# A change to a kernel

A Trainium2 kernel in raw Bass. Each change is traced through the code before it is run; then its result is given, and at the end why.

## The inputs

The reference program's inputs, by name, type and shape:

~~~text
L0_attn_x: float32 [2, 512, 256]
L0_attn_w_qkv: float32 [256, 768]
L0_attn_w_out: float32 [256, 256]
L0_attn_q_gamma: float32 [16]
L0_attn_k_gamma: float32 [16]
L0_ffn_w_gate: float32 [256, 1024]
L0_ffn_w_up: float32 [256, 1024]
L0_ffn_w_down: float32 [1024, 256]
L0_c: float32 [2, 256]
L0_wmod: float32 [256, 1536]
L1_attn_in_proj_w: float32 [512, 256]
L1_attn_gate_proj_w: float32 [512, 256]
L1_attn_out_proj_w: float32 [256, 512]
L1_attn_conv_weight: float32 [512, 4]
L1_attn_conv_bias: float32 [512]
L1_attn_dt_w: float32 [8, 64]
L1_attn_dt_b: float32 [8]
L1_attn_A_log: float32 [8, 64]
L1_attn_B: float32 [8, 64]
L1_attn_C: float32 [8, 64]
L1_attn_D: float32 [8, 64]
L1_ffn_W1: float32 [1024, 256]
L1_ffn_W2: float32 [256, 1024]
L1_ffn_W3: float32 [1024, 256]
L1_c: float32 [2, 256]
L1_wmod: float32 [256, 1536]
~~~

## The kernel

This version passes the check below. Parts that the changes do not touch are left out, as marked.

~~~python
from contextlib import ExitStack
import numpy as np
import concourse.bass as bass
from concourse import mybir
F32 = mybir.dt.float32
R32 = mybir.dt.float32r
I32 = mybir.dt.int32
BF16 = mybir.dt.bfloat16
ALU = mybir.AluOpType
ACT = mybir.ActivationFunctionType
AX = mybir.AxisListType
P = 128
NB, SEQ, D = 2, 512, 256
TT = SEQ // P
DC = D // P
NH, HD = 16, 16
HALF = HD // 2
# ... lines 18 to 20 left out
INNER = 512
KC = INNER // P
SH, SHD = 8, 64
TAPS = 4
SLOT = 64
SHIFT = 3 * HD
HPG = 4
NG = NB * NH // HPG
GPB = NH // HPG
RING = 7
LN_EPS, RMS_EPS = 1e-5, 1e-6
# ... lines 32 to 34 left out
C_ID = 0
C_HAD = C_ID + P
C_MASK = C_HAD + P
C_COS = C_MASK + SEQ
C_SIN = C_COS + TT * HD
# ... lines 40 to 84 stand in the diff
    s += [("ln", 2, 0), ("proj", 0), ("y", 1, 1), ("had",), ("dt", 0), ("ln", 2, 1), ("proj", 1), ("spread", 0), ("dt", 1)]
    s += [("y", 2, 0), ("spread", 1), ("ln", 3, 0)]
    s += gu(3, 0, 0, 4) + [("y", 2, 1)] + gu(3, 0, 4, 7) + [("ln", 3, 1)] + gu(3, 0, 7, 8)
    s += gu(3, 1, 0, 5) + [("y", 3, 0)] + gu(3, 1, 5, 8) + [("y", 3, 1)]
    return s
def products(stage):
# ... lines 91 to 98 stand in the diff
        return [(n, stage[1], j) for j in range(2) for n in ("qT", "kT")]
    if k in ("modT", "mx", "st", "maxT", "oN", "dt"):
        return [stage]
    if k == "pv":
        return []
    if k == "aT":
        return [("aT", stage[1], c) for c in range(DC)]
# ... lines 106 to 116 left out
def adaln_blocks(nc, x, wqkv, wout, gammas, wgu0, wdn0, wmod, cT, wproj, woutp, chan, dtw, dtb, wgu1, w2t, consts, spread_sel, out):
# ... lines 118 to 122 left out
    with ExitStack() as ctx:
        cursor = [(nc.sbuf_base + 31) // 32 * 32]
        def at(name, shape, dt=F32):
            n = int(np.prod(shape[1:])) * (2 if dt == BF16 else 4)
            t = nc.alloc_sbuf_tensor_at(name, shape, dt, offset=cursor[0])
            cursor[0] += (n + 31) // 32 * 32
            return t
        cst = at("cst", [P, C_END])
        sel = at("sel", [P, KC, P], R32)
# ... lines 132 to 135 left out
        neg_a = at("neg_a", [P, KC])
        dtw_s = at("dtw_s", [P, KC, SH])
        dtb_s = at("dtb_s", [SH, 1])
        c_s = at("c_s", [P, 2, DC, NB])
        silu_c = at("silu_c", [P, 2, DC, NB])
        modT = at("modT", [P, 2, 4, DC, NB])
        gates = at("gates", [P, 2, 2, NB, D])
        stats = at("stats", [P, TT, 6])
# ... lines 144 to 152 stand in the diff
        wout_s = at("wout_s", [P, DC, D])
# ... lines 154 to 161 stand in the diff
        hf = at("hf", [P, DC, SEQ])
        yt = at("yt", [P, 2, D])
        area = cursor[0]
        qkp = at("qkp", [P, TT, 2, NH, SLOT], R32)
# ... lines 166 to 174 stand in the diff
        PTc = at("PTc", [P, HPG, SEQ // 2])
        oT = at("oT", [P, SEQ])
        junk = at("junk", [P, 3, SEQ], BF16)
# ... lines 178 to 194 stand in the diff
        pj_hi = at("pj_hi", [P, KC, 2, DC, P], R32)
        pj_lo = at("pj_lo", [P, KC, 2, DC, P], R32)
        wdn_s = at("wdn_s", [P, FC, D])
        woutp_s = at("woutp_s", [P, KC, D])
        w2a = at("w2a", [P, FC, D])
        hidden_at = cursor[0]
        H = at("H", [P, NB, FC, SEQ])
# ... lines 202 to 213 left out
        cursor[0] = hidden_at + NB * FC * SEQ * 4
# ... lines 215 to 227 left out
        ident = cst[:, C_ID:C_ID + P]
# ... lines 229 to 235 left out
        def sem(name):
            return ctx.enter_context(nc.semaphore(name))
        bank_full = [sem(f"bank_full{i}") for i in range(RING)]
        bank_free = [sem(f"bank_free{i}") for i in range(RING)]
        x_in = [sem(f"x_in{b}") for b in range(NB)]
        wq_in, cst_in, wout_in = sem("wq_in"), sem("cst_in"), sem("wout_in")
        wmod_in = [sem("wmod_in0"), sem("wmod_in1")]
        c_in, gam_in, chan_in, sel_in = sem("c_in"), sem("gam_in"), sem("chan_in"), sem("sel_in")
        stage_in = [sem("stage_in0"), sem("stage_in1")]
        wdn_in, woutp_in, w2_in = sem("wdn_in"), sem("woutp_in"), sem("w2_in")
# ... lines 246 to 258 stand in the diff
        conv_begun, xc_done = sem("conv_begun"), sem("xc_done")
        sp_e_done, sp_l_done, dts_done = sem("sp_e_done"), sem("sp_l_done"), sem("dts_done")
        decay_done, skip_done, y_done, comb_done = (
            sem("decay_done"), sem("skip_done"), sem("y_done"), sem("comb_done"))
        w2_mixed = sem("w2_mixed")
        sel_done, rope_done = sem("sel_done"), sem("rope_done")
        def ps(u):
            return bank[place[u][0]]
# ... lines 267 to 269 left out
        def filled(eng, u):
            eng.wait_ge(bank_full[place[u][0]], place[u][1] + 1)
        def read(eng, u):
            eng.wait_ge(bank_free[place[u][0]], place[u][1] + 1)
# ... lines 274 to 277 left out
        def free(ins, u):
            ins.then_inc(bank_free[place[u][0]], 1)
        block = ctx.enter_context(nc.Block())
        NCONST = 5
        @block.sync
        def _(sp):
            xv = x.rearrange("(b t p) d -> b p t d", b=NB, p=P)
            ov = out.rearrange("(b t p) d -> b p t d", b=NB, p=P)
            sp.dma_start(X[:, 0:TT, :], xv[0]).then_inc(x_in[0], 16)
            sp.dma_start(c_s[:], cT).then_inc(c_in, 16)
            sp.dma_start(cst[:], consts).then_inc(cst_in, 16)
            sp.dma_start(wmod_s[:, 0], wmod[:, 0]).then_inc(wmod_in[0], 16)
            sp.dma_start(wq_raw[:], wqkv).then_inc(wq_in, 16)
            sp.dma_start(gam[:], gammas).then_inc(gam_in, 16)
            sp.dma_start(wmod_s[:, 1], wmod[:, 1]).then_inc(wmod_in[1], 16)
            sp.dma_start(X[:, TT:2 * TT, :], xv[1]).then_inc(x_in[1], 16)
# ... lines 294 to 313 stand in the diff
            sp.dma_start(wdn_s[:], wdn0).then_inc(wdn_in, 16)
            sp.wait_ge(x_done, 4)
            sp.dma_start(woutp_s[:], woutp).then_inc(woutp_in, 16)
            sp.dma_start(w2a[:], w2t).then_inc(w2_in, 16)
            for i in range(6, 10):
                stage_load(i)
            for b in range(NB):
                for i in range(TT // 2):
                    sp.wait_ge(x_done, 2 * (2 * 3 + b) + i + 1)
                    sp.dma_start(ov[b][:, 2 * i:2 * i + 2, :], X[:, TT * b + 2 * i:TT * b + 2 * i + 2, :]).then_inc(out_done, 16)
            sp.wait_ge(out_done, 16 * TT)
        @block.gpsimd
        def _(pool):
            g = nc.gpsimd
            chain = [0]
            def link(ins):
                chain[0] += 1
# ... lines 331 to 346 stand in the diff
                    j = i % 4 if i < 4 else i - 6
                    hi_t, lo_t = (gua_hi, gua_lo) if j < 2 else (gub_hi, gub_lo)
                    j = j % 2
                else:
                    hi_t, lo_t, j = pj_hi, pj_lo, i - 4
                pool.wait_ge(stage_in[i % 2], 16 * (i // 2 + 1))
                link(g.tensor_copy(hi_t[:, 2 * j:2 * j + 2], half))
                g.tensor_tensor(lo_t[:, 2 * j:2 * j + 2], half, hi_t[:, 2 * j:2 * j + 2].bitcast(F32), ALU.subtract).then_inc(stage_split, 1)
# ... lines 355 to 364 left out
            def comb(b, k):
                n = KC * b + k
                pool.wait_ge(y_done, n + 1)
                read(pool, ("gt", b, k))
                g.tensor_tensor(gt[b][:, k], yv[:, k % 2], gt[b][:, k], ALU.mult).then_inc(comb_done, 1)
            g.memset(vp[:, :, :, :, HD:32], 0.0).then_inc(pool_consts, 1)
            g.memset(qkp[:, :, :, :, SHIFT:SLOT].bitcast(F32), 0.0).then_inc(pool_consts, 1)
            g.memset(KT[:].bitcast(F32), 0.0).then_inc(pool_consts, 1)
            pool.wait_ge(pool_consts, 3)
            g.memset(vp[:, :, :, :, HD:HD + 1], 1.0).then_inc(pool_consts, 1)
# ... lines 375 to 392 stand in the diff
                    split_stage(3)
            split_stage(4)
            split_stage(5)
# ... lines 396 to 419 left out
        def _(act):
            a = nc.scalar
            chain = [0]
            def link(ins):
                chain[0] += 1
                ins.then_inc(act_chain, 1)
                act.wait_ge(act_chain, chain[0])
            def ln(n, b):
                i, l, k = 2 * n + b, n // 2, 2 * (n % 2)
                read(act, ("modT", l))
                if i:
                    act.wait_ge(h_done, i)
                if n:
                    h_used(act, n - 1, b)
                for c in range(DC):
                    u = ("ln", n, b, c)
                    filled(act, u)
                    sh, sc = modT[:, l, k, c, b:b + 1], modT[:, l, k + 1, c, b:b + 1]
                    a.activation(hf[:, c], ps(u)[:], ACT.Identity, bias=sh, scale=sc)
                    free(a.activation(h_hi[:, b, c], ps(u)[:], ACT.Identity, bias=sh, scale=sc), u)
            def qkv_in(n):
# ... lines 441 to 475 stand in the diff
                for i in range((4, 4, 2)[s]):
                    u = ("st", gr, s, i)
                    filled(act, u)
# ... lines 479 to 482 left out
                    free(a.activation(dst, src, ACT.Exp), u)
            def aT_out(b):
                if b:
                    filled(act, ("y", 0, b - 1, 1))
                for c in range(DC):
                    u = ("aT", b, c)
                    filled(act, u)
                    free(a.copy(aT[:, c], ps(u)[:]), u)
# ... lines 491 to 537 left out
            def spread(b):
# ... lines 539 to 541 left out
                for k in range(KC):
                    n = KC * b + k
                    u = ("spread", b, k)
                    filled(act, u)
# ... lines 546 to 548 left out
                    a.activation(skip[:, k % 2], xc[b][:, k], ACT.Copy, scale=ch[:, k, S_D:S_D + 1]).then_inc(skip_done, 1)
            act.wait_ge(c_in, 16)
            a.activation(silu_c[:], c_s[:], ACT.Silu).then_inc(silu_c_done, 1)
# ... lines 552 to 581 stand in the diff
                    if b == 0 and f == 2:
                        aT_out(1)
                    if f % 4 == 1 and (b or f > 1):
                        n = GB * b + f // 4 - 1
                        absolute(n // GB, n % GB)
                    if b == 0 and f == 6:
                        ln(1, 1)
# ... lines 589 to 608 left out
        def _(dve):
            v = nc.vector
            chain = [0]
            def link(ins):
                chain[0] += 1
                ins.then_inc(dve_chain, 1)
                dve.wait_ge(dve_chain, chain[0])
            def rsqrt(y, x, t):
                link(v.tensor_scalar(y.bitcast(I32), x.bitcast(I32), -0.5, RSQRT_GUESS, ALU.mult, ALU.add))
                for _ in range(3):
                    link(v.tensor_tensor(t, y, y, ALU.mult))
                    link(v.scalar_tensor_tensor(t, t, -0.5, x, ALU.mult, ALU.mult))
                    link(v.scalar_tensor_tensor(y, t, 1.5, y, ALU.add, ALU.mult))
            def ln_stats(n, b):
                i = 2 * n + b
                if n == 0:
                    dve.wait_ge(x_in[b], 16)
                if i:
                    dve.wait_ge(xn_done, i)
                for t in range(TT):
                    last = v.bn_stats(stats[:, t], X[:, TT * b + t])
                link(last)
                for t in range(TT):
                    last = v.bn_aggr(mv[:, t], stats[:, t])
                link(last)
                link(v.tensor_scalar(ln_ve[:], mv[:, :, 1], LN_EPS, None, ALU.add))
                rsqrt(ln_rs[:], ln_ve[:], nt[:, 0:TT])
                if i:
                    filled(dve, ("ln", (i - 1) // 2, (i - 1) % 2, DC - 1))
                for t in range(TT):
                    last = v.tensor_scalar(xn[:, t], X[:, TT * b + t], mv[:, t, 0:1], ln_rs[:, t:t + 1], ALU.subtract, ALU.mult)
                last.then_inc(xn_done, 1)
            def ln_lo(n, b):
                i = 2 * n + b
                read(dve, ("ln", n, b, DC - 1))
                v.tensor_tensor(h_lo[:, b], hf[:], h_hi[:, b].bitcast(F32), ALU.subtract).then_inc(h_done, 1)
# ... lines 645 to 666 stand in the diff
                for w in range(2):
                    s = HD ** -0.5 if w == 0 else 1.0
                    gm = gam[:, w].unsqueeze(1)
                    v.scalar_tensor_tensor(rope_c[:, :, w], cosv, s, gm.broadcast_to([P, TT, HD]), ALU.mult, ALU.mult)
                    for o, g0, sign in ((0, HALF, -1.0), (HALF, 0, 1.0)):
# ... lines 672 to 704 stand in the diff
                        m = TT * h + t + TT * HPG * gr
                        if m >= 3:
                            read(dve, ("mx", (m - 3) // (TT * HPG), (m - 3) // TT % HPG, (m - 3) % TT))
                        free(v.tensor_tensor_reduce(out=junk[:, m % 3, 0:n], in0=ps(u)[:, 0:n], in1=mask[:, SEQ - n:SEQ], scale=1.0,
                                                    scalar=LOWEST, op0=ALU.add, op1=ALU.max,
                                                    accum_out=mx[:, gr % 2, t, h:h + 1]), u)
            def negate(gr):
                u = ("maxT", gr)
                filled(dve, u)
                if gr:
                    dve.wait_ge(shift_in[(gr - 1) % 2], 16 * HPG * ((gr - 1) // 2 + 1))
                free(v.tensor_scalar(negm[:], ps(u)[0:HPG], -1.0, None, ALU.mult), u)
            def pv_out(gr):
                dve.wait_ge(pv_done, 3 * gr + 3)
                if gr:
                    filled(dve, ("oN", gr - 1))
                v.tensor_copy(oT[:], pv_bank[:]).then_inc(pv_free, 1)
            def normalise(gr):
# ... lines 723 to 728 stand in the diff
                    read(dve, ("oN", gr - 1))
                m = ps(u)[:].rearrange("p (t h e) -> p t h e", t=TT, h=HPG)
                link(v.reciprocal(rc[:], m[:, :, :, HD]))
                dst = att[:, :, gb * HPG * HD:(gb + 1) * HPG * HD].rearrange("p t (h d) -> p t h d", d=HD)
                free(v.tensor_tensor(dst, m[:, :, :, 0:HD], rc[:].unsqueeze(3).broadcast_to([P, TT, HPG, HD]), ALU.mult), u)
            def residual(n, b):
                l, k = n // 2, n % 2
                for i in range(TT // 2):
                    u = ("y", n, b, i)
                    filled(dve, u)
                    if 2 * (2 * n + b) + i:
                        dve.wait_ge(x_done, 2 * (2 * n + b) + i)
                    gt_b = gates[:, l, k, b].unsqueeze(1).broadcast_to([P, 2, D])
                    free(v.tensor_tensor(yt[:], ps(u)[:].rearrange("p (t d) -> p t d", t=2), gt_b, ALU.mult), u)
                    read(dve, u)
                    xs = X[:, TT * b + 2 * i:TT * b + 2 * i + 2]
                    v.tensor_tensor(xs, xs, yt[:], ALU.add).then_inc(x_done, 1)
                dve.wait_ge(x_done, 2 * (2 * n + b) + 2)
# ... lines 747 to 791 left out
            def softplus(b):
# ... lines 793 to 802 left out
                v.tensor_tensor(dts[32:32 + SH], sp_c[:], dts[0:SH].bitcast(F32), ALU.subtract).then_inc(dts_done, 1)
            def mix(b):
                for k in range(KC):
# ... lines 806 to 809 left out
                    free(v.scalar_tensor_tensor(drive[:], ps(u)[:], ch[:, k, S_B:S_B + 1], xc[b][:, k], ALU.mult, ALU.mult), u)
                    read(dve, u)
                    if n:
                        dve.wait_ge(y_done, n)
                    link(v.tensor_tensor_scan(state[:], decay[:, k % 2], drive[:], 0.0, ALU.mult, ALU.add))
                    dve.wait_ge(skip_done, n + 1)
                    if n >= 2:
# ... lines 817 to 878 stand in the diff
                for f in range(FC):
                    hidden(1, b, f)
                    if todo:
                        sparsify(*todo.pop(0))
# ... lines 883 to 922 left out
        def _(pe):
            mm, tr = nc.tensor.matmul, nc.tensor.transpose
# ... lines 925 to 928 left out
            def ln(n, b):
                pe.wait_ge(xn_done, 2 * n + b + 1)
                if n == 0 and b == 0:
                    pe.wait_ge(cst_in, 16)
                for c in range(DC):
                    u = ("ln", n, b, c)
                    claim(pe, u)
                    for t in range(TT):
                        last = tr(ps(u)[:, P * t:P * t + P], xn[:, t, P * c:P * c + P], ident)
                    fill(last, u)
            def mod_T(l):
                pe.wait_ge(wmod_in[l], 16)
# ... lines 941 to 962 stand in the diff
                    pe.wait_ge(h_done, b + 1)
                    pe.wait_ge(wq_split, 1)
                for u, o, n in ((("qk", b, t), 0, 2 * D), (("v", b, t), 2 * D, D)):
# ... lines 966 to 971 left out
            def heads(gr):
                b, g4 = gr // GPB, gr % GPB
                pe.wait_ge(qk_split, TT * (b + 1))
                if gr == 0:
                    pe.wait_ge(pool_consts, NCONST)
                for j in range(2):
                    for w, nm in enumerate(("qT", "kT")):
                        u = (nm, gr, j)
                        claim(pe, u)
                        for t in range(TT):
                            h0 = HPG * g4 + 2 * j
                            last = tr(ps(u)[:, P * t:P * t + P], qkp[:, t, w, h0:h0 + 2, :].rearrange("p h e -> p (h e)").bitcast(F32), ident)
                        fill(last, u)
            def score_max(gr, h, t):
# ... lines 986 to 995 stand in the diff
                u = ("maxT", gr)
                read(pe, ("mx", gr, HPG - 1, TT - 1))
                claim(pe, u)
                for t in range(TT):
                    last = tr(ps(u)[0:HPG, P * t:P * t + P], mx[:, gr % 2, t], ident)
                fill(last, u)
            def scores(gr, s, i):
# ... lines 1003 to 1005 left out
                if s == 0 and i == 0:
                    pe.wait_ge(shift_in[w], 16 * HPG * (gr // 2 + 1))
# ... lines 1008 to 1013 left out
            def probs_v(gr, s):
# ... lines 1015 to 1024 left out
                last.then_inc(pv_done, 1)
# ... lines 1026 to 1040 left out
            def down(n, b):
# ... lines 1042 to 1049 left out
                elif n == 2:
                    pe.wait_ge(woutp_in, 16)
                    pe.wait_ge(comb_done, KC * (b + 1))
# ... lines 1053 to 1065 left out
            def gate_up(n, b, f):
# ... lines 1067 to 1070 left out
                hi, lo = (gua_hi, gua_lo) if f < 4 else (gub_hi, gub_lo)
# ... lines 1072 to 1087 left out
            def dt(b):
# ... lines 1089 to 1091 left out
                pe.wait_ge(xc_done, KC * (b + 1))
# ... lines 1093 to 1095 left out
            def spread(b):
                pe.wait_ge(dts_done, b + 1)
                pe.wait_ge(sel_done, 1)
                for k in range(KC):
                    u = ("spread", b, k)
                    claim(pe, u)
                    fill(mm(ps(u)[:], sel[:, k], dts[:], start=True, stop=True), u)
            def hadamard():
                pe.wait_ge(w2_mixed, 1)
                for i in range(FC // 2):
                    u = ("had", i)
                    claim(pe, u)
# ... lines 1108 to 1114 stand in the diff
def shape_constants():
    c = np.zeros((P, C_END), np.float32)
    c[:, C_ID:C_HAD] = np.eye(P, dtype=np.float32)
    i = np.arange(P)
# ... lines 1119 to 1176 left out
~~~

## The check

Each version is built for the chip and then run in the instruction-level simulator with its race detector on. The run must end, and the outputs must be finite and agree with the reference within bounds. A version can fail by a data race, a semaphore race, a deadlock, NaN or inf, wrong values, a read of memory that it has not written, or a refusal by the build. The simulator fills memory that was never written with NaN and refuses most reads of bytes that still belong to an earlier tile.

## Change 1, to the kernel above

~~~diff
--- before.py
+++ after.py
@@ -40,45 +40,36 @@
 C_END = C_SIN + TT * HD
 S_CONV, S_BIAS, S_ALOG, S_B, S_C, S_D, S_END = 0, 4, 5, 6, 7, 8, 9
 def attention_steps(g):
-    last_of_batch = g % GPB == GPB - 1
-    nxt = [] if last_of_batch else [("mx", g + 1, h, t) for h in range(HPG) for t in range(TT)]
-    other = [("qkv", 1, t) for t in range(TT)] if g == GPB - 1 else []
-    steps = []
-    if not last_of_batch:
-        steps.append(("T", g + 1))
-    if g % GPB:
-        steps.append(("oN", g - 1))
-    steps += nxt[:4]
-    nxt = nxt[4:]
+    nxt = [("mx", g + 1, h, t) for h in range(HPG) for t in range(TT)] if g + 1 < NG else []
+    steps = [("oN", g - 1)] if g else []
+    steps += nxt[:6]
+    nxt = nxt[6:]
+    between = {1: [("qkv", 1, 0)], 5: [("qkv", 1, 1)]} if g == 0 else {1: [("qkv", 1, 2)], 5: [("qkv", 1, 3)]} if g == 1 else \
+        {1: [("aT", 0)], 9: [("y", 0, 0)]} if g == GPB else {7: [("ln", 1, 0)]} if g == GPB + 1 else {}
     scores = [("st", g, s, i) for s, n in ((0, 4), (1, 4), (2, 2)) for i in range(n)]
     for i, sc in enumerate(scores):
         steps.append(sc)
-        if i in (3, 7) and other:
-            steps.append(other.pop(0))
+        steps += between.get(i, [])
         if i == 5:
             steps.append(("pv", g, 0))
         if i == 9:
+            if g + 2 < NG:
+                steps.append(("T", g + 2))
             steps.append(("pv", g, 1))
-        take = (len(nxt) + (9 - i)) // (10 - i)
-        steps += nxt[:take]
-        nxt = nxt[take:]
-    if not last_of_batch:
+        elif i % 2 == 0:
+            steps += nxt[:1]
+            nxt = nxt[1:]
+    steps += nxt
+    if g + 1 < NG:
         steps.append(("maxT", g + 1))
-    return steps + [("pv", g, 2)] + other
+    return steps + [("pv", g, 2)]
 def plan():
     def gu(n, b, lo, hi):
         return [("gu", n, b, f) for f in range(lo, hi)]
-    def open_batch(b):
-        return [("T", GPB * b)] + [("mx", GPB * b, h, t) for h in range(HPG) for t in range(TT)] + [("maxT", GPB * b)]
-    s = [("ln", 0, 0), ("modT", 0)] + [("qkv", 0, t) for t in range(TT)] + [("modG", 0), ("modT", 1), ("modG", 1)]
-    s += open_batch(0) + [("ln", 0, 1)]
-    for g in range(GPB):
+    s = [("ln", 0, 0), ("modT", 0)] + [("qkv", 0, t) for t in range(TT)] + [("modT", 1), ("ln", 0, 1), ("gT", 0), ("T", 0), ("gT", 1)]
+    s += [("mx", 0, h, t) for h in range(HPG) for t in range(TT)] + [("maxT", 0), ("T", 1)]
+    for g in range(NG):
         s += attention_steps(g)
-    s += [("oN", GPB - 1)] + open_batch(1) + [("aT", 0), ("y", 0, 0)]
-    for g in range(GPB, NG):
-        s += attention_steps(g)
-        if g == GPB:
-            s += [("ln", 1, 0)]
     s += gu(1, 0, 0, 2) + [("oN", NG - 1)] + gu(1, 0, 2, 3) + [("aT", 1)] + gu(1, 0, 3, 4) + [("y", 0, 1)]
     s += gu(1, 0, 4, 7) + [("ln", 1, 1)] + gu(1, 0, 7, 8)
     s += gu(1, 1, 0, 5) + [("y", 1, 0)] + gu(1, 1, 5, 8)
@@ -91,8 +82,8 @@
     k = stage[0]
     if k == "ln":
         return [("ln", stage[1], stage[2], c) for c in range(DC)]
-    if k == "modG":
-        return [("modG", stage[1], b) for b in range(NB)]
+    if k == "gT":
+        return [("gT", stage[1], w) for w in range(2)]
     if k == "qkv":
         return [("qk",) + stage[1:], ("v",) + stage[1:]]
     if k == "T":
@@ -144,9 +135,11 @@
         mv = at("mv", [P, TT, 2])
         ln_ve = at("ln_ve", [P, TT])
         ln_rs = at("ln_rs", [P, TT])
-        nt = at("nt", [P, 2 * NH])
-        qk_ss = at("qk_ss", [P, 2 * NH])
-        qk_rs = at("qk_rs", [P, 2, 2 * NH])
+        nt = at("nt", [P, TT * 2 * NH])
+        qk_ss = at("qk_ss", [P, TT, 2 * NH])
+        qk_rs = at("qk_rs", [P, TT, 2 * NH])
+        gateT = at("gateT", [P, 2, 2, DC, NB])
+        g_tmp = at("g_tmp", [P, 3, 2, DC, NB])
         X = at("X", [P, NB * TT, D])
         h_hi = at("h_hi", [P, NB, DC, SEQ], R32)
         h_lo = at("h_lo", [P, NB, DC, SEQ], R32)
@@ -154,8 +147,8 @@
         wq_hi = at("wq_hi", [P, DC, 3 * D], R32)
         wq_lo = at("wq_lo", [P, DC, 3 * D], R32)
         w2b_at = cursor[0] - 2 * DC * 3 * D * 4
+        stage_at = cursor[0]
         stage = at("stage", [P, 2, 2, 2, DC, P])
-        gua_at = cursor[0]
         gua_hi = at("gua_hi", [P, FC // 2, 2, DC, P], R32)
         gua_lo = at("gua_lo", [P, FC // 2, 2, DC, P], R32)
         xn = at("xn", [P, TT, D])
@@ -166,9 +159,7 @@
         QT = at("QT", [P, 2, 2, SEQ], R32)
         KT = at("KT", [P, 2, 2, 2, SEQ], R32)
         vp = at("vp", [P, NB, TT, NH, 32])
-        sqt = at("sqt", [P, 2, 2, NH, HD])
-        qn = at("qn", [P, 2, 2, NH, HD])
-        rr = at("rr", [P, 2, 2, NH, HD])
+        rot = at("rot", [P, 2, NH, HD])
         early = cursor[0]
         PTa = at("PTa", [P, HPG, SEQ])
         PTb = at("PTb", [P, HPG, SEQ])
@@ -178,17 +169,18 @@
         mx = at("mx", [P, 2, TT, HPG])
         negm = at("negm", [HPG, SEQ], R32)
         rc = at("rc", [P, TT, HPG])
+        att_at = cursor[0]
         att = at("att", [P, TT, D])
+        aT_at = cursor[0]
         aT = at("aT", [P, DC, SEQ])
-        cursor[0] = early
-        wmod_s = at("wmod_s", [P, 2, DC, 6 * D])
-        g_abs = at("g_abs", [P, 2, D])
-        g_neg = at("g_neg", [P, 2, D])
-        g_sgn = at("g_sgn", [P, 2, D])
-        silu_cb = at("silu_cb", [P, 2, DC, NB, P])
-        sel_raw = g_sgn[:].rearrange("p k d -> p (k d)").rearrange("p (k m) -> p k m", k=KC)
-        cursor[0] = gua_at
-        wq_raw = at("wq_raw", [P, DC, 3 * D])
+        wmod_s = nc.alloc_sbuf_tensor_at("wmod_s", [P, 2, DC, 6 * D], F32, offset=early)
+        g_cols = nc.alloc_sbuf_tensor_at("g_cols", [P, 2, DC, NB, P], F32, offset=att_at)
+        sel_raw = nc.alloc_sbuf_tensor_at("sel_raw", [P, KC, P], F32, offset=aT_at)
+        wq_raw = nc.alloc_sbuf_tensor_at("wq_raw", [P, DC, 3 * D], F32, offset=stage_at)
+        cursor[0] = stage_at
+        sq = at("sq", [P, TT, 2, NH, HD])
+        qn = at("qn", [P, TT, 2, NH, HD])
+        rr = at("rr", [P, TT, 2, NH, HD])
         cursor[0] = area
         gub_hi = at("gub_hi", [P, FC // 2, 2, DC, P], R32)
         gub_lo = at("gub_lo", [P, FC // 2, 2, DC, P], R32)
@@ -246,13 +238,12 @@
         shift_in = [sem("shift_in0"), sem("shift_in1")]
         out_done = sem("out_done")
         pool_consts, pool_chain, dve_chain, act_chain = sem("pool_consts"), sem("pool_chain"), sem("dve_chain"), sem("act_chain")
-        silu_c_done, silu_cb_done, gate_rows = sem("silu_c_done"), sem("silu_cb_done"), sem("gate_rows")
+        silu_c_done, gateT_done, g_cols_done = sem("silu_c_done"), sem("gateT_done"), sem("g_cols_done")
         wq_split_hi, wq_split = sem("wq_split_hi"), sem("wq_split")
         stage_split = sem("stage_split")
         xn_done, h_done = sem("xn_done"), sem("h_done")
-        sq_done, cos_done, roped, qk_high, qk_split = (
-            sem(n) for n in ("sq_done", "cos_done", "roped", "qk_high", "qk_split"))
-        qT_out, kT_out_dve, kT_out_act = sem("qT_out"), sem("kT_out_dve"), sem("kT_out_act")
+        sq_done, cos_done, roped, scaled, qk_high, qk_split = (
+            sem(n) for n in ("sq_done", "cos_done", "roped", "scaled", "qk_high", "qk_split"))
         causal_done, pv_done, pv_free = (
             sem(n) for n in ("causal_done", "pv_done", "pv_free"))
         abs_done, abs_used, sparse_done, x_done = sem("abs_done"), sem("abs_used"), sem("sparse_done"), sem("x_done")
@@ -294,20 +285,25 @@
             sp.dma_start(ch[:], chan).then_inc(chan_in, 16)
             sp.dma_start(dtw_s[:], dtw).then_inc(chan_in, 16)
             sp.dma_start(dtb_s[:], dtb).then_inc(chan_in, 16)
-            sp.dma_start(sel_raw, spread_sel).then_inc(sel_in, 16)
+            sp.dma_start(sel_raw[:], spread_sel).then_inc(sel_in, 16)
             sp.dma_start(wout_s[:], wout).then_inc(wout_in, 16)
             def stage_load(i):
                 src = wgu0[:, 2 * i:2 * i + 2] if i < 4 else wproj[:, 2 * (i - 4):2 * (i - 4) + 2] if i < 6 else wgu1[:, 2 * (i - 6):2 * (i - 6) + 2]
                 if i >= 2:
                     sp.wait_ge(stage_split, i - 1)
                 sp.dma_start(stage[:, i % 2], src).then_inc(stage_in[i % 2], 16)
-            for i in range(4):
-                stage_load(i)
             for g in range(NG):
                 read(sp, ("maxT", g))
                 for h in range(HPG):
                     row = SHIFT + SLOT * (h % 2)
                     sp.dma_start(QT[row:row + 1, g % 2, h // 2, :].bitcast(F32), negm[h:h + 1, :].bitcast(F32)).then_inc(shift_in[g % 2], 16)
+                if g == GPB:
+                    sp.wait_ge(qk_split, NB * TT)
+                    stage_load(0)
+                    stage_load(1)
+                if g == GPB + 2:
+                    stage_load(2)
+                    stage_load(3)
             stage_load(4)
             stage_load(5)
             filled(sp, ("st", NG - 1, 2, 1))
@@ -331,16 +327,24 @@
                 ins.then_inc(pool_chain, 1)
                 pool.wait_ge(pool_chain, chain[0])
             def rope(n):
-                t, s = n % TT, n % 2
+                t = n % TT
                 read(pool, ("qk", n // TT, t))
                 if n == 0:
                     pool.wait_ge(rope_done, 1)
+                else:
+                    pool.wait_ge(roped, n)
                 for lo, hi in ((0, HALF), (HALF, 0)):
                     tab = rope_s[:, t, :, lo:lo + HALF].unsqueeze(2).broadcast_to([P, 2, NH, HALF])
-                    last = g.tensor_tensor(sqt[:, s, :, :, lo:lo + HALF], qn[:, s, :, :, hi:hi + HALF], tab, ALU.mult)
+                    last = g.tensor_tensor(rot[:, :, :, lo:lo + HALF], qn[:, t, :, :, hi:hi + HALF], tab, ALU.mult)
                 link(last)
                 pool.wait_ge(cos_done, n + 1)
-                g.tensor_tensor(rr[:, s], rr[:, s], sqt[:, s], ALU.add).then_inc(roped, 1)
+                g.tensor_tensor(rr[:, t], rr[:, t], rot[:], ALU.add).then_inc(roped, 1)
+            def gate_columns(l):
+                pool.wait_ge(gateT_done, l + 1)
+                if l:
+                    filled(pool, ("gT", l - 1, 1))
+                g.tensor_copy(g_cols[:],
+                              gateT[:, l].unsqueeze(4).broadcast_to([P, 2, DC, NB, P])).then_inc(g_cols_done, 1)
             def split_stage(i):
                 half = stage[:, i % 2]
                 if i < 4 or i >= 6:
@@ -375,18 +379,18 @@
             g.memset(qkp[:, :, 1, :, SHIFT:SHIFT + 1].bitcast(F32), 1.0).then_inc(pool_consts, 1)
             for n in range(TT):
                 rope(n)
-            split_stage(0)
-            split_stage(1)
+            gate_columns(0)
+            gate_columns(1)
             for gr in range(NG):
                 for s, n in ((0, 4), (1, 4), (2, 2)):
                     for i in range(n):
                         causal(gr, s, i)
-                    if gr == GPB - 1 and s:
-                        rope(TT + s - 1)
-                if gr == GPB - 1:
-                    rope(2 * TT - 2)
-                    rope(2 * TT - 1)
-                if gr == NG - 2:
+                    if gr < 2 and s < 2:
+                        rope(TT + 2 * gr + s)
+                if gr == GPB + 1:
+                    split_stage(0)
+                    split_stage(1)
+                if gr == GPB + 2:
                     for j in range(2):
                         filled(pool, ("kT", NG - 1, j))
                     split_stage(2)
@@ -441,35 +445,37 @@
                 b, t = n // TT, n % TT
                 u, v = ("qk", b, t), ("v", b, t)
                 filled(act, u)
-                if n >= 2:
-                    act.wait_ge(roped, n - 1)
-                a.activation(sqt[:, n % 2].rearrange("p a h d -> p (a h d)"), ps(u)[:], ACT.Square).then_inc(sq_done, 1)
+                if b:
+                    act.wait_ge(roped, n - TT + 1)
+                a.activation(sq[:, t].rearrange("p a h d -> p (a h d)"), ps(u)[:], ACT.Square).then_inc(sq_done, 1)
+                free(a.copy(qn[:, t].rearrange("p a h d -> p (a h d)"), ps(u)[:]), u)
                 filled(act, v)
                 if n == 0:
                     act.wait_ge(pool_consts, NCONST)
                 free(a.copy(vp[:, b, t, :, 0:HD], ps(v)[:, 0:D].rearrange("p (h d) -> p h d", d=HD)), v)
             def qk_hi(n):
                 t = n % TT
-                act.wait_ge(roped, n + 1)
+                act.wait_ge(scaled, n + 1)
                 if n == TT:
                     filled(act, ("kT", GPB - 1, 1))
-                a.copy(qkp[:, t, :, :, 0:HD], rr[:, n % 2])
-                a.copy(qkp[:, t, 0, :, 2 * HD:3 * HD], rr[:, n % 2, 0])
-                a.copy(qkp[:, t, 1, :, HD:2 * HD], rr[:, n % 2, 1]).then_inc(qk_high, 1)
+                a.copy(qkp[:, t, :, :, 0:HD], rr[:, t])
+                a.copy(qkp[:, t, 0, :, 2 * HD:3 * HD], rr[:, t, 0])
+                a.copy(qkp[:, t, 1, :, HD:2 * HD], rr[:, t, 1]).then_inc(qk_high, 1)
+            def gates_out(l):
+                for w in range(2):
+                    u = ("gT", l, w)
+                    filled(act, u)
+                    free(a.copy(gates[:, l, w].rearrange("p b d -> p (b d)"), ps(u)[:]), u)
             def heads_out(gr):
                 if gr >= 2:
-                    act.wait_ge(pv_done, 3 * (gr - 1))
+                    filled(act, ("st", gr - 2, 2, 1))
                 for j in range(2):
-                    u = ("qT", gr, j)
+                    u, w = ("qT", gr, j), ("kT", gr, j)
                     filled(act, u)
                     free(a.copy(QT[:, gr % 2, j], ps(u)[:]), u)
-                if gr == 0:
-                    act.wait_ge(pool_consts, NCONST)
-                for j in range(2):
-                    u = ("kT", gr, j)
-                    filled(act, u)
-                    a.copy(KT[0:SLOT, gr % 2, j, 0], ps(u)[0:SLOT])
-                    free(a.copy(KT[SLOT:P, gr % 2, j, 1], ps(u)[SLOT:P]), u)
+                    filled(act, w)
+                    a.copy(KT[0:SLOT, gr % 2, j, 0], ps(w)[0:SLOT])
+                    free(a.copy(KT[SLOT:P, gr % 2, j, 1], ps(w)[SLOT:P]), w)
             def exps(gr, s):
                 if gr:
                     act.wait_ge(pv_done, 3 * (gr - 1) + s + 1)
@@ -552,30 +558,31 @@
             act.wait_ge(wq_in, 16)
             a.copy(wq_hi[:], wq_raw[:]).then_inc(wq_split_hi, 1)
             ln(0, 0)
-            for n in range(TT + 2):
-                if n < TT:
-                    qkv_in(n)
-                if n >= 2:
-                    qk_hi(n - 2)
+            for n in range(TT):
+                qkv_in(n)
+            qk_hi(0)
+            qk_hi(1)
+            ln(0, 1)
+            qk_hi(2)
+            qk_hi(3)
+            gates_out(0)
             heads_out(0)
-            ln(0, 1)
+            gates_out(1)
+            heads_out(1)
             for gr in range(NG):
-                if gr % GPB < GPB - 1:
-                    heads_out(gr + 1)
                 for s in range(3):
                     exps(gr, s)
-                    if gr == GPB - 1:
-                        qkv_in(TT + s)
-                        if s:
-                            qk_hi(TT + s - 1)
-                if gr == GPB - 1:
-                    qkv_in(2 * TT - 1)
-                    qk_hi(2 * TT - 2)
-                    qk_hi(2 * TT - 1)
-                    heads_out(GPB)
-                    aT_out(0)
-                if gr == GPB:
-                    ln(1, 0)
+                    if gr < 2 and s < 2:
+                        qkv_in(TT + 2 * gr + s)
+                    if gr == 2 and s < 2:
+                        qk_hi(TT + 2 * s)
+                        qk_hi(TT + 2 * s + 1)
+                    if gr == GPB and s == 0:
+                        aT_out(0)
+                    if gr == GPB + 1 and s == 1:
+                        ln(1, 0)
+                if gr + 2 < NG:
+                    heads_out(gr + 2)
             for b in range(NB):
                 for f in range(FC):
                     gu(1, b, f)
@@ -645,22 +652,17 @@
             def mod_out(l):
                 u = ("modT", l)
                 filled(dve, u)
-                m = ps(u)[:, 0:16].rearrange("p (k c b) -> p k c b", k=4, c=DC)
-                v.tensor_copy(modT[:, l, 0:4:2], m[:, 0:4:2])
-                free(v.tensor_scalar(modT[:, l, 1:4:2], m[:, 1:4:2], 1.0, None, ALU.add), u)
-            def gates_out(l):
-                for b in range(NB):
-                    if l or b:
-                        dve.wait_ge(gate_rows, NB * l + b)
-                    u = ("modG", l, b)
-                    filled(dve, u)
-                    gv = ps(u)[:].rearrange("p (k d) -> p k d", k=2)
-                    v.tensor_scalar(g_abs[:], gv, 0.25, None, ALU.max)
-                    v.tensor_scalar(g_neg[:], gv, -1.0, 0.25, ALU.mult, ALU.max)
-                    free(v.tensor_scalar(g_sgn[:], gv, 0.0, 2.0, ALU.is_ge, ALU.mult), u)
-                    read(dve, u)
-                    link(v.tensor_tensor(g_abs[:], g_abs[:], g_neg[:], ALU.max))
-                    v.scalar_tensor_tensor(gates[:, l, :, b], g_sgn[:], -1.0, g_abs[:], ALU.add, ALU.mult).then_inc(gate_rows, 1)
+                m = ps(u)[:, 0:24].rearrange("p (k c b) -> p k c b", k=6, c=DC)
+                v.tensor_copy(modT[:, l, 0:4:2], m[:, 0:6:3])
+                v.tensor_scalar(modT[:, l, 1:4:2], m[:, 1:6:3], 1.0, None, ALU.add)
+                gv = m[:, 2:6:3]
+                v.tensor_scalar(g_tmp[:, 0], gv, 0.25, None, ALU.max)
+                v.tensor_scalar(g_tmp[:, 1], gv, -1.0, 0.25, ALU.mult, ALU.max)
+                free(v.tensor_scalar(g_tmp[:, 2], gv, 0.0, 2.0, ALU.is_ge, ALU.mult), u)
+                read(dve, u)
+                link(v.tensor_tensor(g_tmp[:, 0], g_tmp[:, 0], g_tmp[:, 1], ALU.max))
+                v.scalar_tensor_tensor(gateT[:, l], g_tmp[:, 2], -1.0, g_tmp[:, 0], ALU.add, ALU.mult).then_inc(gateT_done, 1)
+                dve.wait_ge(gateT_done, l + 1)
             def rope_tables():
                 dve.wait_ge(gam_in, 16)
                 dve.wait_ge(cst_in, 16)
@@ -672,33 +674,37 @@
                         gs = gam[:, w, g0:g0 + HALF].unsqueeze(1).broadcast_to([P, TT, HALF])
                         last = v.scalar_tensor_tensor(rope_s[:, :, w, o:o + HALF], sinv[:, :, o:o + HALF], s * sign, gs, ALU.mult, ALU.mult)
                 last.then_inc(rope_done, 1)
-            def rms_stats(n):
+            def rms_cos(n):
+                b, t = n // TT, n % TT
                 dve.wait_ge(sq_done, n + 1)
-                link(v.tensor_reduce(qk_ss[:], sqt[:, n % 2].rearrange("p a h d -> p (a h) d"), AX.X, ALU.add))
-                link(v.tensor_scalar(qk_ss[:], qk_ss[:], 1.0 / HD, RMS_EPS, ALU.mult, ALU.add))
-                rsqrt(qk_rs[:, n % 2], qk_ss[:], nt[:])
-            def rms_rope(n):
-                b, t, s = n // TT, n % TT, n % 2
-                u = ("qk", b, t)
-                if n >= 2:
-                    dve.wait_ge(qk_split, n - 1)
-                rs = qk_rs[:, s].unsqueeze(2).broadcast_to([P, 2 * NH, HD])
-                free(v.tensor_tensor(qn[:, s].rearrange("p a h d -> p (a h) d"), ps(u)[:].rearrange("p (h d) -> p h d", d=HD),
-                                rs, ALU.mult), u)
-                read(dve, u)
+                link(v.tensor_reduce(qk_ss[:, t], sq[:, t].rearrange("p a h d -> p (a h) d"), AX.X, ALU.add))
+                read(dve, ("qk", b, t))
                 if n == 0:
                     dve.wait_ge(rope_done, 1)
                 tab = rope_c[:, t].unsqueeze(2).broadcast_to([P, 2, NH, HD])
-                v.tensor_tensor(rr[:, s], qn[:, s], tab, ALU.mult).then_inc(cos_done, 1)
+                if b:
+                    dve.wait_ge(qk_split, n - TT + 1)
+                v.tensor_tensor(rr[:, t], qn[:, t], tab, ALU.mult).then_inc(cos_done, 1)
+            def rms_scale(b, lo, hi):
+                x = qk_ss[:, lo:hi].rearrange("p t h -> p (t h)")
+                y = qk_rs[:, lo:hi].rearrange("p t h -> p (t h)")
+                link(v.tensor_scalar(x, x, 1.0 / HD, RMS_EPS, ALU.mult, ALU.add))
+                rsqrt(y, x, nt[:, 0:(hi - lo) * 2 * NH])
+                for t in range(lo, hi):
+                    dve.wait_ge(roped, TT * b + t + 1)
+                    q = rr[:, t].rearrange("p a h d -> p (a h) d")
+                    v.tensor_tensor(q, q, qk_rs[:, t].unsqueeze(2).broadcast_to([P, 2 * NH, HD]), ALU.mult).then_inc(scaled, 1)
             def qk_lo(n):
-                t, s = n % TT, n % 2
+                t = n % TT
                 dve.wait_ge(qk_high, n + 1)
-                v.tensor_tensor(qkp[:, t, 0, :, HD:2 * HD], rr[:, s, 0], qkp[:, t, 0, :, 0:HD].bitcast(F32), ALU.subtract)
-                v.tensor_tensor(qkp[:, t, 1, :, 2 * HD:3 * HD], rr[:, s, 1], qkp[:, t, 1, :, 0:HD].bitcast(F32),
+                v.tensor_tensor(qkp[:, t, 0, :, HD:2 * HD], rr[:, t, 0], qkp[:, t, 0, :, 0:HD].bitcast(F32), ALU.subtract)
+                v.tensor_tensor(qkp[:, t, 1, :, 2 * HD:3 * HD], rr[:, t, 1], qkp[:, t, 1, :, 0:HD].bitcast(F32),
                                 ALU.subtract).then_inc(qk_split, 1)
-            def maxima(gr):
+            def maxima(gr, lo=0, hi=HPG * TT):
                 for h in range(HPG):
                     for t in range(TT):
+                        if not lo <= TT * h + t < hi:
+                            continue
                         u = ("mx", gr, h, t)
                         n = P * (t + 1)
                         filled(dve, u)
@@ -723,6 +729,8 @@
                 u = ("oN", gr)
                 gb = gr % GPB
                 filled(dve, u)
+                if gr == 0:
+                    filled(dve, ("gT", 1, 1))
                 if gr == GPB:
                     filled(dve, ("aT", 0, DC - 1))
                 if gr:
@@ -817,62 +825,54 @@
                         dve.wait_ge(comb_done, n - 1)
                     v.scalar_tensor_tensor(yv[:, k % 2], state[:], ch[:, k, S_C:S_C + 1], skip[:, k % 2], ALU.mult, ALU.add).then_inc(y_done, 1)
             ln_stats(0, 0)
-            dve.wait_ge(silu_c_done, 1)
-            v.tensor_copy(silu_cb[:].rearrange("p l c b m -> p (l c b) m"),
-                          silu_c[:].rearrange("p l c b -> p (l c b)").unsqueeze(2).broadcast_to([P, 2 * DC * NB, P])).then_inc(silu_cb_done, 1)
             dve.wait_ge(wq_split_hi, 1)
             v.tensor_tensor(wq_lo[:], wq_raw[:], wq_hi[:].bitcast(F32), ALU.subtract).then_inc(wq_split, 1)
             mod_out(0)
             ln_lo(0, 0)
             rope_tables()
-            rms_stats(0)
-            for n in range(1, TT + 3):
-                if n < TT:
-                    rms_stats(n)
-                if n >= 3:
-                    qk_lo(n - 3)
-                if n <= TT:
-                    rms_rope(n - 1)
-                if n == TT + 1:
-                    ln_stats(0, 1)
+            ln_stats(0, 1)
+            rms_cos(0)
+            rms_cos(1)
+            rms_scale(0, 0, 2)
+            rms_cos(2)
+            rms_cos(3)
+            qk_lo(0)
+            qk_lo(1)
+            rms_scale(0, 2, 4)
+            mod_out(1)
+            qk_lo(2)
+            ln_lo(0, 1)
+            qk_lo(3)
             dve.wait_ge(sel_in, 16)
-            v.tensor_copy(sel[:], sel_raw).then_inc(sel_done, 1)
-            dve.wait_ge(sel_done, 1)
-            gates_out(0)
-            mod_out(1)
-            gates_out(1)
-            dve.wait_ge(gate_rows, 2 * NB)
+            v.tensor_copy(sel[:], sel_raw[:]).then_inc(sel_done, 1)
             maxima(0)
             negate(0)
-            ln_lo(0, 1)
             for gr in range(NG):
-                if gr % GPB:
+                if gr:
                     normalise(gr - 1)
-                if gr % GPB < GPB - 1:
-                    maxima(gr + 1)
+                if gr == GPB + 1:
+                    ln_stats(1, 0)
+                if gr + 1 < NG:
+                    maxima(gr + 1, 0, 8)
+                    if gr == 1:
+                        rms_cos(TT + 1)
+                        rms_cos(TT + 2)
+                        rms_cos(TT + 3)
+                    if gr == 2:
+                        rms_scale(1, 0, TT)
+                    maxima(gr + 1, 8, 12)
+                    if gr == 0:
+                        rms_cos(TT)
+                    if gr == 2:
+                        for t in range(TT):
+                            qk_lo(TT + t)
+                    if gr == GPB + 1:
+                        ln_lo(1, 0)
+                    maxima(gr + 1, 12, 16)
                     negate(gr + 1)
                     pv_out(gr)
-                if gr == GPB - 1:
-                    rms_stats(TT)
-                    rms_rope(TT)
-                    rms_stats(TT + 1)
-                    rms_rope(TT + 1)
-                    pv_out(gr)
-                    qk_lo(TT)
-                    rms_stats(TT + 2)
-                    rms_rope(TT + 2)
-                    qk_lo(TT + 1)
-                    rms_stats(TT + 3)
-                    rms_rope(TT + 3)
-                    qk_lo(TT + 2)
-                    qk_lo(TT + 3)
-                    normalise(gr)
-                    maxima(GPB)
-                    negate(GPB)
-                    residual(0, 0)
-                if gr == GPB:
-                    ln_stats(1, 0)
-                    ln_lo(1, 0)
+                    if gr == GPB:
+                        residual(0, 0)
             pv_out(NG - 1)
             todo = []
             for b in range(NB):
@@ -941,22 +941,22 @@
                 pe.wait_ge(silu_c_done, 1)
                 u = ("modT", l)
                 claim(pe, u)
-                for ki, kind in enumerate((0, 1, 3, 4)):
+                for kind in range(6):
                     for c in range(DC):
-                        o = 2 * (DC * ki + c)
+                        o = 2 * (DC * kind + c)
                         for kc in range(DC):
                             last = mm(ps(u)[:, o:o + NB], wmod_s[:, l, kc, D * kind + P * c:D * kind + P * c + P],
                                       silu_c[:, l, kc], start=kc == 0, stop=kc == DC - 1)
                 fill(last, u)
-            def mod_G(l):
-                pe.wait_ge(silu_cb_done, 1)
-                for b in range(NB):
-                    u = ("modG", l, b)
+            def gates_T(l):
+                pe.wait_ge(g_cols_done, l + 1)
+                for w in range(2):
+                    u = ("gT", l, w)
                     claim(pe, u)
-                    for ki, kind in enumerate((2, 5)):
-                        for kc in range(DC):
-                            last = mm(ps(u)[:, D * ki:D * ki + D], silu_cb[:, l, kc, b], wmod_s[:, l, kc, D * kind:D * kind + D],
-                                      start=kc == 0, stop=kc == DC - 1)
+                    for b in range(NB):
+                        for c in range(DC):
+                            o = D * b + P * c
+                            last = tr(ps(u)[:, o:o + P], g_cols[:, w, c, b], ident)
                     fill(last, u)
             def qkv(b, t):
                 if t == 0:
@@ -986,10 +986,9 @@
                 u = ("mx", gr, h, t)
                 claim(pe, u)
                 s = gr % 2
-                if h == 0 and t == 0:
-                    read(pe, ("qT", gr, 1))
-                    read(pe, ("kT", gr, 0))
-                    read(pe, ("kT", gr, 1))
+                if h % 2 == 0 and t == 0:
+                    read(pe, ("qT", gr, h // 2))
+                    read(pe, ("kT", gr, h // 2))
                 fill(mm(ps(u)[:, 0:P * (t + 1)], QT[:, s, h // 2, P * t:P * t + P], KT[:, s, h // 2, h % 2, 0:P * (t + 1)],
                         start=True, stop=True), u)
             def max_T(gr):
@@ -1108,7 +1107,7 @@
                     for c in range(2):
                         last = mm(ps(u)[:, D * c:D * c + D], had, w2b[:, 2 * i + c], start=True, stop=True)
                     fill(last, u)
-            run = {"ln": ln, "modT": mod_T, "modG": mod_G, "qkv": qkv, "T": heads, "mx": score_max, "maxT": max_T, "st": scores, "pv": probs_v,
+            run = {"ln": ln, "modT": mod_T, "gT": gates_T, "qkv": qkv, "T": heads, "mx": score_max, "maxT": max_T, "st": scores, "pv": probs_v,
                    "oN": out_T, "aT": att_T, "y": down, "gu": gate_up, "proj": proj, "dt": dt, "spread": spread, "had": hadamard}
             for s in stages:
                 run[s[0]](*s[1:])
~~~

### Trace

1. Hunks in order.
- Plan: `attention_steps` and `plan` rewritten; new PE order for mx, st, T, oN, qkv, gT.
- `products`: modG becomes gT, two products per layer.
- Small tiles: nt, qk_ss, qk_rs grow; gateT and g_tmp are new.
- Layout: stage_at replaces gua_at; rot replaces sqt; sq/qn/rr sit at stage_at; wmod_s, g_cols, sel_raw, wq_raw become explicit overlays.
- Semaphores: gateT_done, g_cols_done, scaled added; silu_cb_done and gate_rows gone.
- SP: stage loads 0 to 3 move to g == 4 and g == 6.
- Pool: rope uses rot; gate_columns added; ropes 4 to 7 move into gr 0 and 1; splits move.
- ACT: qkv_in also copies qn, qk_hi waits scaled, gates_out added, heads_out two groups ahead.
- DVE: mod_out computes gates; rms_cos and rms_scale added; `maxima(gr, lo, hi)` is cut in pieces.
- PE: mod_T over six kinds; gates_T; score_max reads per head pair.

2. Overlay at stage_at. Is wq_raw (2*768*4 = 6144 B) still read when sq (8192 B) is written? ACT writes sq[:, 0] after `filled(act, u)` for ("qk", 0, 0), and PE issues that product after `pe.wait_ge(wq_split, 1)`, which DVE's last read of wq_raw increments. Ordered. sq + qn + rr = 24576 B, exactly stage (8192) plus gua_hi and gua_lo (16384), so xn is untouched. The stage loads follow `sp.wait_ge(qk_split, NB * TT)`, after the last rr read.

3. Overlays at early, att_at and aT_at. PTa, PTb, PTc, oT, junk take 8192+8192+4096+2048+3072 = 25600 B; wmod_s takes 24576 B and overlaps the start of junk. DVE writes junk in maxima(0) after mod_out(1), whose `filled` follows PE's last wmod_s read. g_cols is 4096 B, the size of att; normalise(0) carries `filled(dve, ("gT", 1, 1))`. sel_raw (2048 B) is read before any aT write. The attention area loses 10240 B to the rope buffers while the fixed part gains about 1.2 KB; the later-phase total includes omitted tiles and cannot be formed.

4. Gates. `m[:, 2:6:3]` picks kinds 2 and 5, `0:6:3` picks 0 and 3, `1:6:3` picks 1 and 4; columns reach 24. g_tmp is read after `read(dve, u)` and a link. Pool copies gateT, in SBUF, to g_cols, so the ban on GpSimd touching PSUM in the Trainium skill's PSUM page is respected. Transposing equal columns gives equal rows of d values, and gates[:, l, w] is [b, d] as residual reads it. Values agree.

5. RMS after rope: the scale is per head and rope is linear inside a head, so the result is the same. In rms_cos for b=1 the wait `qk_split, n - TT + 1` protects rr; qkv_in waits `roped, n - TT + 1` before overwriting sq and qn. n=4 waits for 1, n=7 for 4. No race there.

6. Opening. DVE reaches qk_lo(3) after rms_scale(0, 2, 4) needing roped 4, mod_out(1), and ln_lo(0, 1). ACT runs ln(0, 1) before qk_hi(2), and PE puts the ln(0,1) transposes before gT and T(0). Pool's ropes 0 to 3 need only cos_done 1 to 4. Thus qk_split reaches 4 and T(0) proceeds, then mx 0, maxT 0, T(1).

7. Steps of a group by hand. Six mx of g+1 (indices 0 to 5) stand first; even i = 0, 2, 4, 6, 8 add indices 6, 7, 8, 9, 10. At i == 9 come T(g+2), then pv(g, 1). Only then `steps += nxt` adds indices 11 to 15. Index 11 is (h=2, t=3), since 4*2+3 = 11.

8. Does DVE ask for index 11 too soon? `maxima(gr + 1, 8, 12)` includes 11 and waits `filled(dve, u)` on it. That is a wait for PE to pass T(g+2) and pv(g, 1). What do these need from DVE work placed after this call?

9. g = 2. T(4) runs `heads(4)`: b = 4 // 4 = 1, so `pe.wait_ge(qk_split, TT * (b + 1))` needs 8. Increments so far: qk_lo(0) to qk_lo(3), value 4. The other four are `qk_lo(TT + t)` in DVE's gr == 2 block, printed after `maxima(gr + 1, 8, 12)`. DVE stands at mx(3, 2, 3), index 11, which PE issues after T(4). PE waits for DVE and DVE for PE. No other engine increments qk_split. The cycle has no timing in it, as both are in-order instruction streams.

10. g = 0, the same piece. Pool after causal(0, 0, ·) runs rope(4), with `pool.wait_ge(cos_done, n + 1)` = 5. The fifth increment is rms_cos(4), which DVE issues after maxima(1, 8, 12), so after mx(1, 2, 3) is filled. PE issues that product after pv(0, 1). Pool's causal(0, 1, ·) stand behind rope(4). The waits of probs_v are left out; if pv(0, 1) waits for the masking of its s = 1 probabilities, the stall comes already in group 0. This is possible from print, not proved; step 9 does not need it.

11. Other places. heads_out(gr) waits `filled(act, ("st", gr - 2, 2, 1))`, the last scores using that QT/KT half, so the double buffer holds. The shift DMA for gr follows maxT(gr), hence all score_max(gr). SP's wait for stage_split 2 at g = 6 depends only on causal(5), no cycle. qk_hi(4) waits for kT(3, 1), issued at g = 1, fine.

12. Weighing. Layout, gate values and the SBUF reuse traced above close. The cycle of step 9 is certain on every schedule: PE at `qk_split` 8, DVE at mx(3, 2, 3). Step 10 would give the same kind of failure sooner. The forecast is a deadlock, with no earlier race or bad value found in the printed lines.

Verdict before the run: it deadlocks (chance of passing: 3 in 100).

### Result

The version deadlocked.

~~~text
DeadlockException: Deadlock detected!
simulate(): machine quiescent with 49 timeline(s) still parked — deadlock:
  core 0 I-1471: parked on SemWait { wait: SyncWait { sync_type: semaphore, id: 102, ant_name: Some("bank_full2"), wait_mode: sem_ge_imm, wait_value: Some(11), wait_reg: None }, receive_overhead_ns: 11 }
  core 0 I-162: parked on SemWait { wait: SyncWait { sync_type: semaphore, id: 107, ant_name: Some("bank_free0"), wait_mode: sem_ge_imm, wait_value: Some(12), wait_reg: None }, receive_overhead_ns: 0 }
  core 0 I-284: parked on SemWait { wait: SyncWait { sync_type: semaphore, id: 146, ant_name: Some("cos_done"), wait_mode: sem_ge_imm, wait_value: Some(5), wait_reg: None }, receive_overhead_ns: 35 }
  core 0 I-2921: parked on SemWait { wait: SyncWait { sync_type: semaphore, id: 151, ant_name: Some("causal_done"), wait_mode: sem_ge_imm, wait_value: Some(8), wait_reg: None }, receive_overhead_ns: 29 }
[cut]
~~~

## Trying a fix

Step 10 found it: `cos_done` 5 is `rope(4)`, `causal_done` 8 is `pv(0, 1)`, `bank_full2` 11 is `mx(1, 2, 3)`; the message is cut. DVE must serve `rope(4)`, `rope(5)` and step 9's `qk_lo` calls before index 11, and free `y` before index 12 reuses its bank.

~~~diff
--- before.py
+++ after.py
@@ -856,12 +856,14 @@
                     maxima(gr + 1, 0, 8)
                     if gr == 1:
-                        rms_cos(TT + 1)
                         rms_cos(TT + 2)
                         rms_cos(TT + 3)
                     if gr == 2:
                         rms_scale(1, 0, TT)
-                    maxima(gr + 1, 8, 12)
+                    maxima(gr + 1, 8, 11)
                     if gr == 0:
                         rms_cos(TT)
+                        rms_cos(TT + 1)
+                    if gr == GPB:
+                        residual(0, 0)
                     if gr == 2:
                         for t in range(TT):
@@ -869,9 +871,7 @@
                     if gr == GPB + 1:
                         ln_lo(1, 0)
-                    maxima(gr + 1, 12, 16)
+                    maxima(gr + 1, 11, 16)
                     negate(gr + 1)
                     pv_out(gr)
-                    if gr == GPB:
-                        residual(0, 0)
             pv_out(NG - 1)
             todo = []
~~~

Index 10 precedes `T(g + 2)` and `pv(g, 1)`, so both cycles open. `rms_cos(5)` joins group 0 because `rope(5)` stands before `causal(0, 2, ·)`, which `pv_out(0)` likely needs. The message's counts fit banks handed out in turn over 7; then `mx(5, 3, 0)` reuses the first `y(0, 0)` bank, so `residual(0, 0)` moves ahead. The printed waits then close for all groups. Left-out waits and overlays, or a race that the deadlock hid, remain the risk. Chance of passing: 70 in 100.

The patched version passed the check.

The run confirms that the patch lets every stream end with right values; nothing was run on a chip. The patch cures the fault. The "must serve" above is too strong for `rope(5)`: index 11 does not need it. It is due before `pv_out(0)` if `pv(0, 2)` waits for its masking as `pv(0, 1)` does; that wait is in lines left out. The `y` bank reuse is a guess at the left-out `place`, and no run tested the `residual(0, 0)` move alone. That residual no longer follows group 4's last maxima and `pv_out(4)`.

## Why change 1 failed

Each engine runs its stream in order, so a wait ends only if its increment needs nothing that stands later in the waiting stream. Before the change `open_batch(1)` put T(4) behind all of group 3's maxima, and group 3 had no next maxima between the ropes of batch 1. The Trainium skill's page on debugging hangs lists unsatisfiable semaphore waits as a hang cause, so a chip would hang too (not run).

The trace in hindsight. The forecast was right. Steps 7 and 8 decided it. The run stopped at step 10's cycle. Step 10 left it "possible from print, not proved", since the waits of `probs_v` are left out; the parked waits settle that. Step 9's cycle is sound in the code but lies later and was not reached; the patched version removes it.

Step 11 is false in "depends only on causal(5)": `split_stage` also waits `stage_in`, and the first loads wait for `qk_split` 8. That SP's wait closes no cycle of its own holds. Step 12 is false in "certain on every schedule": group 0 stops all schedules first, so PE never stands at `qk_split` 8 nor DVE at mx(3, 2, 3). Step 10 also omitted `rope(5)`, whose `rms_cos(TT + 1)` follows `maxima(gr + 1, 0, 8)` at gr == 1.

To carry over. When a change reorders hand-written engine streams, take each wait and follow the streams that lead to its increment, through every engine. Check that none of them needs anything that the waiting engine issues after that wait, beginning with the first group.
